# A change to a kernel

A Trainium2 kernel in raw Bass. Each change is traced through the code before it is run; then its result is given, and at the end why.

## The inputs

From the reference program:

~~~python
kernel_name = 'mk_prb_d1_jaxref_r8_114a4e'
~~~

The reference program's inputs, by name, type and shape:

~~~text
L0_attn_x: float32 [4, 512, 256]
L0_attn_wq: float32 [256, 2048]
L0_attn_w_down: float32 [256, 128]
L0_attn_w_up: float32 [128, 4096]
L0_attn_wo: float32 [2048, 256]
L0_ffn_gate_w: float32 [8, 256]
L0_ffn_w1: float32 [8, 256, 176]
L0_ffn_w2: float32 [8, 176, 256]
L0_ffn_w3: float32 [8, 256, 176]
L0_ffn_sw1: float32 [256, 176]
L0_ffn_sw2: float32 [176, 256]
L0_ffn_sw3: float32 [256, 176]
~~~

## The kernel

This version passes the check below. Parts that the changes do not touch are left out, as marked.

~~~python
from contextlib import ExitStack
import concourse.bass as bass
import numpy as np
from concourse import mybir
B, T, D = 4, 512, 256
H, DH, DL = 16, 128, 128
E, HID, TOP_K = 8, 176, 2
ROUTED_SCALE = 2.5
ROPE_BASE = 10000.0
EPS = 1e-5
SCALE = DH ** -0.5
P = 128
KD = D // P
NT = T // P
TT = B * NT
PAIRS = H // 2
HIDDEN = (E + 1) * HID
HTILES = -(-HIDDEN // P)
FPAIRS = -(-HTILES // 2)
SLOTS = H * B
BODY = 16
LOOPS = 3
LEAD = 3
CPARTS = 3
BIG = 1e30
# ... lines 26 to 30 left out
ALU = mybir.AluOpType
ACT = mybir.ActivationFunctionType
WQ, WK, WUV, WO = 0, 512, 768, 1024
ATTN_COLS = 1536
W1, W3, W2 = 0, 512, 1024
FFN_COLS = 1536
PT_AT = [0, 512, 896, 1152]
PR_AT = [0, 128, 384, 768]
PROBS = 1280
# ... lines 40 to 45 left out
def moe_attention_kernel(nc, x_d, attn_d, ffn_d, wdown_d, gate_d, cos_d, sin_d, mask_d, ident_d,
                         iota_d, sel_d, out_d):
    with ExitStack() as ctx:
        def sb(name, shape, dt=F32):
            return ctx.enter_context(nc.sbuf_tensor(name, shape, dt))
        def ps(name, shape):
            return ctx.enter_context(nc.psum_tensor(name, shape, F32))
        def sem(name):
            return ctx.enter_context(nc.semaphore(name))
        acc = sb("acc", [P, TT, D])
        xn_hi = sb("xn_hi", [P, KD, B * T], F32R)
        xn_lo = sb("xn_lo", [P, KD, B * T], F32R)
        ct_hi = sb("ct_hi", [P, B * T], F32R)
        ct_lo = sb("ct_lo", [P, B * T], F32R)
        c_hi = sb("c_hi", [P, TT, DL], F32R)
        c_lo = sb("c_lo", [P, TT, DL], F32R)
        combT = sb("combT", [CPARTS * (E + 1), B * T], BF16)
        cos_t = sb("cos_t", [P, T])
        sin_t = sb("sin_t", [P, T])
        mask = sb("mask", [P, T])
        ident = sb("ident", [P, P])
        raw_a = sb("raw_a", [P, ATTN_COLS])
        raw_f = sb("raw_f", [P, FFN_COLS])
        wa_hi = sb("wa_hi", [P, 2, WUV], F32R)
# ... lines 70 to 72 left out
        wf_hi = sb("wf_hi", [P, 2, FFN_COLS], F32R)
# ... lines 74 to 79 left out
        probs = sb("probs", [P, 2, PROBS])
# ... lines 81 to 84 left out
        th = sb("th", [P, T])
        act = sb("act", [P, T])
        g_hi = sb("g_hi", [P, T], F32R)
        g_lo = sb("g_lo", [P, T], F32R)
# ... lines 89 to 91 left out
        bn = sb("bn", [P, TT, 6])
        mv = sb("mv", [P, TT, 2])
        std = sb("std", [P, TT])
        rstd = sb("rstd", [P, 3, TT])
        gate_r = sb("gate_r", [P, KD, E])
        gate = sb("gate", [P, KD, 2 * E], F32R)
        iota = sb("iota", [P, E])
        top = sb("top", [P, TT, 8])
        topi = sb("topi", [P, TT, 8], U32)
        topf = sb("topf", [P, TT, 2])
        tsum = sb("tsum", [P, 2, TT])
        topw = sb("topw", [P, TT, 2])
        partb = sb("partb", [P, TT, CPARTS * (E + 1)], BF16)
        s_bank = [ps(f"scores{i}", [P, T]) for i in range(2)]
        pt_bank = ps("probs_t", [P, T])
        u_bank = ps("u_acc", [P, T])
        qk_bank = ps("qk_proj", [P, T])
        f_bank = ps("ffn", [P, T])
        out_bank = ps("out_acc", [P, NT, D])
        out_flat = out_bank[:, :, :].rearrange("p i d -> p (i d)")
        ld_x, ld_const = [sem(f"ld_x{b}") for b in range(B)], sem("ld_const")
        ld_a, ld_f = sem("ld_a"), sem("ld_f")
        st_out = sem("st_out")
        stats, var_ok, std_ok, rstd_ok = sem("stats"), sem("var_ok"), sem("std_ok"), sem("rstd_ok")
        xn_ok, xt_ok, xhi_ok, xlo_ok = sem("xn_ok"), sem("xt_ok"), sem("xhi_ok"), sem("xlo_ok")
        wd_hi_ok, wd_lo_ok = sem("wd_hi_ok"), sem("wd_lo_ok")
        ct_ok, craw_ok, cthi_ok, ctlo_ok = sem("ct_ok"), sem("craw_ok"), sem("cthi_ok"), sem("ctlo_ok")
        c_ok, chi_ok, clo_ok = sem("c_ok"), sem("chi_ok"), sem("clo_ok")
        logit_ok, lcopy_ok, sig_ok, tanh_ok = sem("logit_ok"), sem("lcopy_ok"), sem("sig_ok"), sem("tanh_ok")
        gate_step, part_ok, partT_ok, comb_ok = sem("gate_step"), sem("part_ok"), sem("partT_ok"), sem("comb_ok")
        wa_hi_ok, wa_lo_ok = sem("wa_hi_ok"), sem("wa_lo_ok")
        wf_hi_ok, wf_lo_ok = sem("wf_hi_ok"), sem("wf_lo_ok")
        m_ok, m_hi_ok, m_lo_ok = sem("m_ok"), sem("m_hi_ok"), sem("m_lo_ok")
# ... lines 125 to 130 left out
        d_done, y_done, out_free = sem("d_done"), sem("y_done"), sem("out_free")
        h_ok, tanh_h_ok, gated_ok = sem("h_ok"), sem("tanh_h_ok"), sem("gated_ok")
        up_ok, upm_ok, cw_ok, g_ok = sem("up_ok"), sem("upm_ok"), sem("cw_ok"), sem("g_ok")
        ghi_ok, glo_ok = sem("ghi_ok"), sem("glo_ok")
        scores_seen = sem("scores_seen")
        N_CONST = 7
        wd_hi = pt_hi[:, 0:D].rearrange("p (k n) -> p k n", k=KD)
        wd_lo = pt_lo[:, 0:D].rearrange("p (k n) -> p k n", k=KD)
        wd_r = th[:, 0:D].rearrange("p (k n) -> p k n", k=KD)
        xn = probs[:, :, 0:4 * D].rearrange("p a (t d) -> p a t d", d=D)
        craw = swapped
        score = th[:, D:].rearrange("p (t e) -> p t e", t=TT)
        comb = probs[:, :, 4 * D:4 * D + TT * (E + 1)].rearrange("p k (t e) -> p k t e", t=TT)
        part = act[:, 0:TT * CPARTS * (E + 1)].rearrange("p (t e) -> p t e", t=TT)
        def f32(ap):
            return ap.bitcast(F32)
        def need(eng, semaphore, value, fused=True):
            if isinstance(value, int):
                if value > 0:
                    eng.wait_ge(semaphore, value)
                return
            eng.wait_ge(semaphore, value)
            if not fused:
                eng.sem_inc(scores_seen)
        def run_slots(eng, slot):
            for s in range(-LEAD, 0):
                slot(0, s)
            with eng.Fori(0, LOOPS) as it:
                for s in range(BODY):
                    slot(it, s)
            for s in range(LOOPS * BODY, SLOTS):
                slot(0, s)
        def exists(it, m):
            return True if not isinstance(it, int) else 0 <= m < SLOTS
# ... lines 165 to 168 left out
        def at(it, per_slot, m):
            return it * (BODY * per_slot) + m * per_slot
        def pair_at(it, q):
            return it * 2 + q
# ... lines 173 to 177 left out
        block = ctx.enter_context(nc.Block())
        @block.sync
        def _(sp):
            sp.dma_start(ident[:, :], ident_d).then_inc(ld_const, 16)
            for b in range(B):
                sp.dma_start(acc[:, NT * b:NT * b + NT, :],
                             x_d[b].rearrange("(i p) d -> p i d", p=P)).then_inc(ld_x[b], 16)
            sp.dma_start(wd_r, wdown_d.rearrange("(k p) n -> p k n", p=P)).then_inc(ld_const, 16)
            sp.dma_start(gate_r[:, :, :], gate_d.rearrange("(k p) n -> p k n", p=P)).then_inc(ld_const, 16)
            sp.dma_start(iota[:, :], iota_d).then_inc(ld_const, 16)
            sp.dma_start(raw_a[:, :], attn_d[0]).then_inc(ld_a, 16)
            sp.dma_start(cos_t[:, :], cos_d).then_inc(ld_const, 16)
            sp.dma_start(sin_t[:, :], sin_d).then_inc(ld_const, 16)
            sp.dma_start(mask[:, :], mask_d).then_inc(ld_const, 16)
            sp.dma_start(raw_f[:, :], ffn_d[0]).then_inc(ld_f, 16)
            sp.dma_start(sel[:, 0, :], sel_d[0]).then_inc(ld_f, 16)
            def attn_weights(p):
                sp.wait_ge(wa_hi_ok, p + 1)
                sp.wait_ge(wa_lo_ok, p + 1)
                sp.wait_ge(m_ok, p + 1)
                sp.dma_start(raw_a[:, :], attn_d[bass.ds(p + 1, 1)].rearrange("a p n -> p (a n)")).then_inc(ld_a, 16)
            def ffn_weights(p, parity):
                sp.wait_ge(wf_hi_ok, p + 1)
                sp.wait_ge(wf_lo_ok, p + 1)
                sp.dma_start(raw_f[:, :], ffn_d[bass.ds(p + 1, 1)].rearrange("a p n -> p (a n)")).then_inc(ld_f, 16)
                sp.wait_ge(cw_ok, 8 * p + 1)
                sp.dma_start(sel[:, parity, :], sel_d[bass.ds(p + 1, 1)].rearrange("a p n -> p (a n)")).then_inc(ld_f, 16)
            with sp.Fori(0, LOOPS) as it:
                for q in range(2):
                    attn_weights(it * 2 + q)
                    ffn_weights(it * 2 + q, (q + 1) % 2)
            attn_weights(2 * LOOPS)
            for b in range(B):
                sp.wait_ge(out_free, 1 + B * (PAIRS - 1) + b + 1)
                sp.dma_start(out_d[b].rearrange("(i p) d -> p i d", p=P),
                             acc[:, NT * b:NT * b + NT, :]).then_inc(st_out, 16)
            sp.wait_ge(st_out, 16 * B)
        @block.tensor
        def _(pe):
            def product(out, pairs, start, stop, **kw):
                n = 0
                for (a_hi, a_lo), (b_hi, b_lo) in pairs:
                    for a, b in ((a_hi, b_hi), (a_hi, b_lo), (a_lo, b_hi)):
                        last = pe.matmul(out, a, b, start=start and n == 0,
                                         stop=stop and n == 3 * len(pairs) - 1, **kw)
                        n += 1
                return last
            def value_output(parity):
                for hp in range(2):
                    last = pe.matmul(qk_bank[:, hp * D:hp * D + D], raw_a[:, WUV + hp * DL:WUV + hp * DL + DL],
                                     raw_a[:, WO + hp * D:WO + hp * D + D], start=True, stop=True)
                last.then_inc(m_ok, 1)
            pe.wait_ge(ld_const, 16 * N_CONST)
            banks = [s_bank, [pt_bank, qk_bank]]
            for b in range(B):
                for i in range(NT):
# ... lines 234 to 244 left out
            for b in range(B):
                pe.wait_ge(xhi_ok, KD * (b + 1))
                pe.wait_ge(xlo_ok, KD * (b + 1))
                pe.wait_ge(cthi_ok, b) if b else None
                pe.wait_ge(ctlo_ok, b) if b else None
                product(u_bank[:, :], [((wd_hi[:, k, :], wd_lo[:, k, :]),
                                        (xn_hi[:, k, b * T:b * T + T], xn_lo[:, k, b * T:b * T + T]))
                                       for k in range(KD)], True, True).then_inc(ct_ok, 1)
                for i in range(NT):
                    t = NT * b + i
                    for n, (a, k) in enumerate((a, k) for a in (xn_hi, xn_lo) for k in range(KD)):
                        last = pe.matmul(f_bank[:, t * 2 * E:(t + 1) * 2 * E], a[:, k, t * P:t * P + P],
                                         gate[:, k, :], start=n == 0, stop=n == 3)
                last.then_inc(logit_ok, 1)
                pe.wait_ge(craw_ok, b + 1)
                if b:
                    pe.wait_ge(chi_ok, b)
                    pe.wait_ge(clo_ok, b)
                for i in range(NT):
                    last = pe.transpose(out_flat[:, i * P:i * P + P], craw[:, b % 2, i * P:i * P + P], ident[:, :])
                last.then_inc(c_ok, 1)
            pe.wait_ge(ld_a, 16)
            value_output(0)
            for b in range(B):
                pe.wait_ge(part_ok, 1)
                if b:
                    pe.wait_ge(comb_ok, b)
                for i in range(NT):
                    last = pe.transpose(out_flat[0:CPARTS * (E + 1), T + i * P:T + i * P + P],
                                        part[:, NT * b + i, :], ident[:, :])
                last.then_inc(partT_ok, 1)
            pe.wait_ge(comb_ok, B)
            pe.wait_ge(chi_ok, B)
            pe.wait_ge(clo_ok, B)
            pe.wait_ge(ctlo_ok, B)
            pe.wait_ge(m_hi_ok, 1)
            pe.wait_ge(m_lo_ok, 1)
            def where(m):
                return (m // 8) % 2, (m % 8) // 2, m % 2
            def x_of(b):
                return [(xn_hi[:, k, b * T:b * T + T], xn_lo[:, k, b * T:b * T + T]) for k in range(KD)]
# ... lines 286 to 304 left out
            def scores(it, m, i):
                if not exists(it, m):
                    return
                k = NT - 1 - i
                if k == 0:
                    need(pe, rhi_ok, at(it, 2, m + 1))
                    need(pe, rlo_ok, at(it, 2, m + 1))
                need(pe, exp_ok, at(it, 4, m) + k - 1)
                q, n = (m % 2, 0, slice(i * P, i * P + P)), (i + 1) * P
                product(s_bank[i % 2][:, 0:n],
                        [((qk_hi[:, q[0], 0, q[2]], qk_lo[:, q[0], 0, q[2]]),
                          (qk_hi[:, m % 2, 1, 0:n], qk_lo[:, m % 2, 1, 0:n]))], True, True).then_inc(score_ok, 1)
# ... lines 317 to 327 left out
            def weighted(it, m, j):
                if not exists(it, m):
                    return
                if j == 0:
                    need(pe, uhi_ok, at(it, 1, m))
                    need(pe, ulo_ok, at(it, 1, m))
                need(pe, ptlo_ok, at(it, 4, m) + j + 1)
                _, b, _ = where(m)
                t, a, n = NT * b + j, PT_AT[j], T - j * P
                last = product(u_bank[:, j * P:T], [((c_hi[:, t, :], c_lo[:, t, :]),
                                                     (pt_hi[:, a:a + n], pt_lo[:, a:a + n]))], j == 0, j == NT - 1)
                if j == NT - 1:
                    last.then_inc(u_ok, 1)
# ... lines 341 to 396 left out
            def slot(it, s):
                y, d = outputs(it, s)
                q, r = prep(it, s)
                transposes(it, s + 1, 0)
                if r == 4:
                    need(pe, m_hi_ok, pair_at(it, q) + 1)
                    need(pe, m_lo_ok, pair_at(it, q) + 1)
                project(it, s + 3, 0)
                combine(it, s)
                scores(it, s + 2, 3)
                weighted(it, s + 1, 0)
                transposes(it, s + 1, 1)
                d()
                scores(it, s + 2, 2)
                weighted(it, s + 1, 1)
                transposes(it, s + 1, 2)
                project(it, s + 3, 1)
                scores(it, s + 2, 1)
                hidden(it, s + 1, 0)
                weighted(it, s + 1, 2)
                transposes(it, s + 1, 3)
                scores(it, s + 2, 0)
                y()
                if r == 3:
                    need(pe, cosm_ok, at(it, 2, s + 4))
                    need(pe, ld_a, (pair_at(it, q) + 1) * 16)
                    value_output(q % 2)
                hidden(it, s + 1, 1)
                weighted(it, s + 1, 3)
            run_slots(pe, slot)
        @block.scalar
        def _(ac):
            def m_parts(p_count, parity):
                need(ac, m_ok, p_count)
                ac.activation(m_hi[:, parity, :], qk_bank[:, :], ACT.Copy).then_inc(m_hi_ok, 1)
            ac.wait_ge(ld_const, 16 * N_CONST)
            ac.activation(wd_hi, wd_r, ACT.Copy).then_inc(wd_hi_ok, 1)
            ac.activation(gate[:, :, 0:E], gate_r[:, :, :], ACT.Copy).then_inc(wd_hi_ok, 1)
            ac.wait_ge(var_ok, 1)
            ac.activation(std[:, :], rstd[:, 0, :], ACT.Sqrt).then_inc(std_ok, 1)
            banks = [s_bank, [pt_bank, qk_bank]]
            for b in range(B):
                ac.wait_ge(xt_ok, NT * (b + 1))
                for k in range(KD):
                    ac.activation(xn_hi[:, k, b * T:b * T + T], banks[b % 2][k][:, :], ACT.Copy).then_inc(xhi_ok, 1)
            for b in range(B):
                ac.wait_ge(ct_ok, b + 1)
                if b >= 2:
                    ac.wait_ge(c_ok, b - 1)
                ac.activation(craw[:, b % 2, :], u_bank[:, :], ACT.Copy).then_inc(craw_ok, 1)
                ac.activation(ct_hi[:, b * T:b * T + T], u_bank[:, :], ACT.Copy).then_inc(cthi_ok, 1)
                ac.wait_ge(c_ok, b + 1)
                ac.activation(c_hi[:, NT * b:NT * b + NT, :].rearrange("p i d -> p (i d)"),
                              out_flat[:, 0:T], ACT.Copy).then_inc(chi_ok, 1)
            ac.wait_ge(ld_a, 16)
            ac.activation(wa_hi[:, 0, :], raw_a[:, 0:WUV], ACT.Copy).then_inc(wa_hi_ok, 1)
            ac.wait_ge(ld_f, 32)
            ac.activation(wf_hi[:, 0, :], raw_f[:, :], ACT.Copy).then_inc(wf_hi_ok, 1)
            m_parts(1, 0)
            ac.wait_ge(logit_ok, B)
            ac.activation(score[:, :, :].rearrange("p t e -> p (t e)"), f_bank[:, 0:TT * 2 * E],
                          ACT.Copy).then_inc(lcopy_ok, 1)
            ac.wait_ge(sig_ok, 1)
            ac.activation(score[:, :, E:2 * E], score[:, :, 0:E], ACT.Tanh, scale=0.5).then_inc(tanh_ok, 1)
            for b in range(B):
                ac.wait_ge(partT_ok, b + 1)
                ac.activation(combT[:, b * T:b * T + T], out_flat[0:CPARTS * (E + 1), T:2 * T],
                              ACT.Copy).then_inc(comb_ok, 1)
            def swap(it, m, which):
                if not exists(it, m):
                    return
# ... lines 468 to 473 left out
            def rot_parts(it, m, which):
                if not exists(it, m):
                    return
                need(ac, rot_ok, at(it, 2, m) + which + 1)
                need(ac, score_ok, at(it, 4, m - 1))
                ac.activation(qk_hi[:, m % 2, which, :], rot[:, which, :], ACT.Copy).then_inc(rhi_ok, 1)
# ... lines 480 to 518 left out
            def weights(it, s):
                q, r = prep(it, s)
                if r not in (2, 3, 4):
                    return
                if r == 2:
                    need(ac, d_done, at(it, 1, 8 * (q - 1) + 2))
                    need(ac, ld_a, (pair_at(it, q) + 1) * 16)
                    ac.activation(wa_hi[:, q % 2, :], raw_a[:, 0:WUV], ACT.Copy).then_inc(wa_hi_ok, 1)
                if r == 3:
                    m_parts(pair_at(it, q) + 1, q % 2)
                if r == 4 and (not isinstance(it, int) or q < FPAIRS):
                    need(ac, ld_f, (pair_at(it, q) + 1) * 32)
                    ac.activation(wf_hi[:, q % 2, :], raw_f[:, :], ACT.Copy).then_inc(wf_hi_ok, 1)
            def slot(it, s):
                u_parts(it, s)
                pt_parts(it, s + 1, 0)
                swap(it, s + 3, 0)
                g_parts(it, s)
                exps(it, s + 2, 3)
                pt_parts(it, s + 1, 1)
                rot_parts(it, s + 3, 0)
                exps(it, s + 2, 2)
                pt_parts(it, s + 1, 2)
                swap(it, s + 3, 1)
                exps(it, s + 2, 1)
                tanh(it, s + 1)
                pt_parts(it, s + 1, 3)
                exps(it, s + 2, 0)
                weights(it, s)
                rot_parts(it, s + 3, 1)
            run_slots(ac, slot)
        @block.gpsimd
        def _(pool):
            def parts_of(p_count_a, parity):
                need(pool, wa_hi_ok, p_count_a)
                pool.tensor_tensor(wa_lo[:, parity, :], raw_a[:, 0:WUV], f32(wa_hi[:, parity, :]),
                                   ALU.subtract).then_inc(wa_lo_ok, 1)
            def ffn_parts(part_no, parity, p_count):
                need(pool, wf_hi_ok, p_count)
                c = slice(512 * part_no, 512 * part_no + 512)
                ins = pool.tensor_tensor(wf_lo[:, parity, c], raw_f[:, c], f32(wf_hi[:, parity, c]), ALU.subtract)
                if part_no == 2:
                    ins.then_inc(wf_lo_ok, 1)
            pool.wait_ge(ld_const, 16 * N_CONST)
            parts_of(1, 0)
            for n in range(3):
                ffn_parts(n, 0, 1)
            def sin_product(it, m, which):
                if not exists(it, m):
                    return
                need(pool, swap_ok, at(it, 2, m) + which + 1)
                pool.tensor_tensor(swapped[:, which, :], swapped[:, which, :], sin_t[:, :],
                                   ALU.mult).then_inc(sinm_ok, 1)
            def rot_parts(it, m, which):
                if not exists(it, m):
                    return
                need(pool, rhi_ok, at(it, 2, m) + which + 1)
                pool.tensor_tensor(qk_lo[:, m % 2, which, :], rot[:, which, :], f32(qk_hi[:, m % 2, which, :]),
                                   ALU.subtract).then_inc(rlo_ok, 1)
            def g_parts(it, m):
                f = ffn(it, m)
                if f is None:
                    return
                need(pool, ghi_ok, at(it, 1, f + 1))
                pool.tensor_tensor(g_lo[:, :], act[:, :], f32(g_hi[:, :]), ALU.subtract).then_inc(glo_ok, 1)
            def weights(it, s):
                q, r = prep(it, s)
                if r == 2:
                    parts_of(pair_at(it, q) + 1, q % 2)
                if r in (4, 5, 6) and (not isinstance(it, int) or q < FPAIRS):
                    ffn_parts(r - 4, q % 2, pair_at(it, q) + 1)
            def slot(it, s):
                sin_product(it, s + 3, 0)
                g_parts(it, s)
                rot_parts(it, s + 3, 0)
                sin_product(it, s + 3, 1)
                weights(it, s)
                rot_parts(it, s + 3, 1)
            run_slots(pool, slot)
        @block.vector
        def _(ve):
            steps = [0]
            def step(ins):
                steps[0] += 1
                ins.then_inc(gate_step, 1)
                ve.wait_ge(gate_step, steps[0])
            def flat(ap):
                return ap.rearrange("p t e -> p (t e)")
            ve.memset(comb[:, :, :, :], 0.5).then_inc(out_free, 1)
            for b in range(B):
                ve.wait_ge(ld_x[b], 16)
                for t in range(NT * b, NT * b + NT):
                    last = ve.bn_stats(bn[:, t, :], acc[:, t, :])
                last.then_inc(stats, 1)
                ve.wait_ge(stats, b + 1)
                for t in range(NT * b, NT * b + NT):
                    last = ve.bn_aggr(mv[:, t, :], bn[:, t, :])
            step(last)
            step(ve.tensor_scalar(rstd[:, 0, :], mv[:, :, 1], EPS, None, ALU.add))
            ve.nop().then_inc(var_ok, 1)
            ve.wait_ge(std_ok, 1)
            step(ve.reciprocal(rstd[:, 1, :], std[:, :]))
            step(ve.tensor_tensor(rstd[:, 2, :], rstd[:, 0, :], rstd[:, 1, :], ALU.mult))
            step(ve.tensor_tensor(rstd[:, 2, :], rstd[:, 2, :], rstd[:, 1, :], ALU.mult))
            step(ve.tensor_scalar(rstd[:, 2, :], rstd[:, 2, :], -0.5, 1.5, ALU.mult, ALU.add))
            step(ve.tensor_tensor(rstd[:, 0, :], rstd[:, 2, :], rstd[:, 1, :], ALU.mult))
            banks = [s_bank, [pt_bank, qk_bank]]
            def x_low(b):
                for k in range(KD):
                    ve.wait_ge(xhi_ok, KD * b + k + 1)
                    ve.tensor_tensor(xn_lo[:, k, b * T:b * T + T], banks[b % 2][k][:, :],
                                     f32(xn_hi[:, k, b * T:b * T + T]), ALU.subtract).then_inc(xlo_ok, 1)
            for b in range(B):
                for t in range(NT * b, NT * b + NT):
                    if t >= 8:
                        ve.wait_ge(xt_ok, t - 7)
                    ve.tensor_scalar(xn[:, t // 4 % 2, t % 4, :], acc[:, t, :], mv[:, t, 0:1], rstd[:, 0, t:t + 1],
                                     ALU.subtract, ALU.mult).then_inc(xn_ok, 1)
                if b >= 1:
                    x_low(b - 1)
            x_low(B - 1)
            ve.wait_ge(wd_hi_ok, 2)
            ve.tensor_tensor(wd_lo, wd_r, f32(wd_hi), ALU.subtract).then_inc(wd_lo_ok, 1)
            ve.tensor_tensor(gate[:, :, E:2 * E], gate_r[:, :, :], f32(gate[:, :, 0:E]),
                             ALU.subtract).then_inc(wd_lo_ok, 1)
            for b in range(B):
                ve.wait_ge(cthi_ok, b + 1)
                ve.tensor_tensor(ct_lo[:, b * T:b * T + T], u_bank[:, :], f32(ct_hi[:, b * T:b * T + T]),
                                 ALU.subtract).then_inc(ctlo_ok, 1)
                ve.wait_ge(chi_ok, b + 1)
                ve.tensor_tensor(flat(c_lo[:, NT * b:NT * b + NT, :]), out_flat[:, 0:T],
                                 f32(flat(c_hi[:, NT * b:NT * b + NT, :])), ALU.subtract).then_inc(clo_ok, 1)
            def m_parts(p_count, parity):
                need(ve, m_hi_ok, p_count)
                ve.tensor_tensor(m_lo[:, parity, :], qk_bank[:, :], f32(m_hi[:, parity, :]),
                                 ALU.subtract).then_inc(m_lo_ok, 1)
            m_parts(1, 0)
            ve.wait_ge(lcopy_ok, 1)
            ve.tensor_tensor(score[:, :, 0:E], score[:, :, 0:E], score[:, :, E:2 * E],
                             ALU.add).then_inc(sig_ok, 1)
            ve.wait_ge(tanh_ok, 1)
# ... lines 660 to 663 left out
            for t in range(TT):
                last = ve.max_index(topi[:, t, :], top[:, t, :], score[:, t, 0:E])
            step(last)
            step(ve.tensor_copy(topf[:, :, :], topi[:, :, 0:TOP_K]))
            step(ve.tensor_tensor(tsum[:, 0, :], top[:, :, 0], top[:, :, 1], ALU.add))
            step(ve.tensor_scalar(tsum[:, 0, :], tsum[:, 0, :], 1e-20, None, ALU.add))
            step(ve.reciprocal(tsum[:, 1, :], tsum[:, 0, :]))
            for k in range(TOP_K):
                last = ve.scalar_tensor_tensor(out=topw[:, :, k], in0=top[:, :, k], scalar=0.5 * ROUTED_SCALE,
                                               in1=tsum[:, 1, :], op0=ALU.mult, op1=ALU.mult)
            step(last)
            for t in range(TT):
                for k in range(TOP_K):
                    last = ve.tensor_scalar(comb[:, k, t, 0:E], iota[:, :], topf[:, t, k:k + 1],
                                            topw[:, t, k:k + 1], ALU.is_equal, ALU.mult)
            step(last)
            step(ve.tensor_tensor(comb[:, 0, :, 0:E], comb[:, 0, :, 0:E], comb[:, 1, :, 0:E], ALU.add))
            for n in range(CPARTS):
                c = slice(n * (E + 1), (n + 1) * (E + 1))
                step(ve.tensor_copy(partb[:, :, c], comb[:, 0, :, :]))
                step(ve.tensor_copy(part[:, :, c], partb[:, :, c]))
                step(ve.tensor_tensor(comb[:, 0, :, :], comb[:, 0, :, :], part[:, :, c], ALU.subtract))
            ve.nop().then_inc(part_ok, 1)
            def cos_product(it, m, which):
                if not exists(it, m):
                    return
                need(ve, swap_ok, at(it, 2, m) + which + 1)
                need(ve, rlo_ok, at(it, 2, m - 1) + which + 1)
                ve.tensor_tensor(rot[:, which, :], qk_bank[:, :], cos_t[:, :], ALU.mult).then_inc(cosm_ok, 1)
# ... lines 693 to 707 left out
            def invert_sum(it, m, i):
                if not exists(it, m):
                    return
                need(ve, exp_ok, at(it, 4, m) + NT - i)
                ve.reciprocal(rsum[:, m % 2, i:i + 1], sums[:, m % 2, i:i + 1]).then_inc(rsum_ok, 1)
            def normalise(it, m, i):
                if not exists(it, m):
                    return
                need(ve, rsum_ok, at(it, 4, m) + NT - i)
                a = probs[:, m % 2, PR_AT[i]:PR_AT[i] + (i + 1) * P]
                ve.tensor_scalar(a, a, rsum[:, m % 2, i:i + 1], None, ALU.mult).then_inc(prob_ok, 1)
# ... lines 719 to 757 left out
            def slot(it, s):
                q, r = prep(it, s)
                times_bank(it, s, up_ok, gated_ok, upm_ok)
                u_parts(it, s)
                pt_parts(it, s + 1, 0)
                times_bank(it, s, cw_ok, upm_ok, g_ok)
                row_max(it, s + 2, 3)
                cos_product(it, s + 3, 0)
                invert_sum(it, s + 2, 3)
                pt_parts(it, s + 1, 1)
                normalise(it, s + 2, 3)
                rotate(it, s + 3, 0)
                row_max(it, s + 2, 2)
                pt_parts(it, s + 1, 2)
                invert_sum(it, s + 2, 2)
                row_max(it, s + 2, 1)
                normalise(it, s + 2, 2)
                cos_product(it, s + 3, 1)
                invert_sum(it, s + 2, 1)
                gate_h(it, s + 1)
                normalise(it, s + 2, 1)
                pt_parts(it, s + 1, 3)
                row_max(it, s + 2, 0)
                rotate(it, s + 3, 1)
                invert_sum(it, s + 2, 0)
                add_out(it, s)
                normalise(it, s + 2, 0)
                if r == 3:
                    m_parts(pair_at(it, q) + 1, q % 2)
            run_slots(ve, slot)
# ... lines 788 to 809 left out
def _constants():
# ... lines 811 to 814 left out
    mask = np.zeros((P, T), np.float32)
    mask[:, T - P:] = np.where(np.arange(P)[:, None] >= np.arange(P)[None, :], 0.0, -BIG)
    iota = np.tile(np.arange(E, dtype=np.float32), (P, 1))
# ... lines 818 to 820 left out
    sel = np.where(np.tile(chosen, (CPARTS, 1)), bf16_one, np.uint16(0))
# ... lines 822 to 824 left out
def kernel(**inputs):
# ... lines 826 to 828 left out
    ins = {
        "x": np.ascontiguousarray(a["L0_attn_x"]),
        "attn": _pairs_of_heads(a["L0_attn_wq"], a["L0_attn_w_up"], a["L0_attn_wo"]),
        "ffn": _pairs_of_hidden(a["L0_ffn_w1"], a["L0_ffn_w3"], a["L0_ffn_w2"],
                                a["L0_ffn_sw1"], a["L0_ffn_sw3"], a["L0_ffn_sw2"]),
        "wdown": np.ascontiguousarray(a["L0_attn_w_down"]),
# ... lines 835 to 838 left out
    aps = {name: nc.dram_tensor(f"in_{name}", v.shape, mybir.dt.from_np(v.dtype), kind="ExternalInput").ap()
           for name, v in ins.items()}
    out = nc.dram_tensor("out", (B, T, D), F32, kind="ExternalOutput").ap()
# ... lines 842 to 846 left out
~~~

## The check

Each version is built for the chip and then run in the instruction-level simulator with its race detector on. The run must end, and the outputs must be finite and agree with the reference within bounds. A version can fail by a data race, a semaphore race, a deadlock, NaN or inf, wrong values, a read of memory that it has not written, or a refusal by the build. The simulator fills memory that was never written with NaN and refuses most reads of bytes that still belong to an earlier tile.

## Change 1, to the kernel above

~~~diff
--- before.py
+++ after.py
@@ -110,6 +110,7 @@
         out_bank = ps("out_acc", [P, NT, D])
         out_flat = out_bank[:, :, :].rearrange("p i d -> p (i d)")
         ld_x, ld_const = [sem(f"ld_x{b}") for b in range(B)], sem("ld_const")
+        ld_table = sem("ld_table")
         ld_a, ld_f = sem("ld_a"), sem("ld_f")
         st_out = sem("st_out")
         stats, var_ok, std_ok, rstd_ok = sem("stats"), sem("var_ok"), sem("std_ok"), sem("rstd_ok")
@@ -118,7 +119,7 @@
         ct_ok, craw_ok, cthi_ok, ctlo_ok = sem("ct_ok"), sem("craw_ok"), sem("cthi_ok"), sem("ctlo_ok")
         c_ok, chi_ok, clo_ok = sem("c_ok"), sem("chi_ok"), sem("clo_ok")
         logit_ok, lcopy_ok, sig_ok, tanh_ok = sem("logit_ok"), sem("lcopy_ok"), sem("sig_ok"), sem("tanh_ok")
-        gate_step, part_ok, partT_ok, comb_ok = sem("gate_step"), sem("part_ok"), sem("partT_ok"), sem("comb_ok")
+        gate_step, comb_step, top_ok, part_ok, partT_ok, comb_ok = sem("gate_step"), sem("comb_step"), sem("top_ok"), sem("part_ok"), sem("partT_ok"), sem("comb_ok")
         wa_hi_ok, wa_lo_ok = sem("wa_hi_ok"), sem("wa_lo_ok")
         wf_hi_ok, wf_lo_ok = sem("wf_hi_ok"), sem("wf_lo_ok")
         m_ok, m_hi_ok, m_lo_ok = sem("m_ok"), sem("m_hi_ok"), sem("m_lo_ok")
@@ -133,12 +134,13 @@
         up_ok, upm_ok, cw_ok, g_ok = sem("up_ok"), sem("upm_ok"), sem("cw_ok"), sem("g_ok")
         ghi_ok, glo_ok = sem("ghi_ok"), sem("glo_ok")
         scores_seen = sem("scores_seen")
-        N_CONST = 7
+        N_CONST, N_TABLE = 4, 3
         wd_hi = pt_hi[:, 0:D].rearrange("p (k n) -> p k n", k=KD)
         wd_lo = pt_lo[:, 0:D].rearrange("p (k n) -> p k n", k=KD)
         wd_r = th[:, 0:D].rearrange("p (k n) -> p k n", k=KD)
         xn = probs[:, :, 0:4 * D].rearrange("p a (t d) -> p a t d", d=D)
         craw = swapped
+        ct_banks = [u_bank, s_bank[0]]
         score = th[:, D:].rearrange("p (t e) -> p t e", t=TT)
         comb = probs[:, :, 4 * D:4 * D + TT * (E + 1)].rearrange("p k (t e) -> p k t e", t=TT)
         part = act[:, 0:TT * CPARTS * (E + 1)].rearrange("p (t e) -> p t e", t=TT)
@@ -152,8 +154,10 @@
             eng.wait_ge(semaphore, value)
             if not fused:
                 eng.sem_inc(scores_seen)
-        def run_slots(eng, slot):
+        def run_slots(eng, slot, before_last=None):
             for s in range(-LEAD, 0):
+                if s == -1 and before_last:
+                    before_last()
                 slot(0, s)
             with eng.Fori(0, LOOPS) as it:
                 for s in range(BODY):
@@ -178,17 +182,18 @@
         block = ctx.enter_context(nc.Block())
         @block.sync
         def _(sp):
-            sp.dma_start(ident[:, :], ident_d).then_inc(ld_const, 16)
             for b in range(B):
                 sp.dma_start(acc[:, NT * b:NT * b + NT, :],
                              x_d[b].rearrange("(i p) d -> p i d", p=P)).then_inc(ld_x[b], 16)
-            sp.dma_start(wd_r, wdown_d.rearrange("(k p) n -> p k n", p=P)).then_inc(ld_const, 16)
-            sp.dma_start(gate_r[:, :, :], gate_d.rearrange("(k p) n -> p k n", p=P)).then_inc(ld_const, 16)
-            sp.dma_start(iota[:, :], iota_d).then_inc(ld_const, 16)
+                if b == 0:
+                    sp.dma_start(ident[:, :], ident_d).then_inc(ld_const, 16)
+                    sp.dma_start(wd_r, wdown_d.rearrange("(k p) n -> p k n", p=P)).then_inc(ld_const, 16)
+                    sp.dma_start(gate_r[:, :, :], gate_d.rearrange("(k p) n -> p k n", p=P)).then_inc(ld_const, 16)
+                    sp.dma_start(iota[:, :], iota_d).then_inc(ld_const, 16)
             sp.dma_start(raw_a[:, :], attn_d[0]).then_inc(ld_a, 16)
-            sp.dma_start(cos_t[:, :], cos_d).then_inc(ld_const, 16)
-            sp.dma_start(sin_t[:, :], sin_d).then_inc(ld_const, 16)
-            sp.dma_start(mask[:, :], mask_d).then_inc(ld_const, 16)
+            sp.dma_start(cos_t[:, :], cos_d).then_inc(ld_table, 16)
+            sp.dma_start(sin_t[:, :], sin_d).then_inc(ld_table, 16)
+            sp.dma_start(mask[:, :], mask_d).then_inc(ld_table, 16)
             sp.dma_start(raw_f[:, :], ffn_d[0]).then_inc(ld_f, 16)
             sp.dma_start(sel[:, 0, :], sel_d[0]).then_inc(ld_f, 16)
             def attn_weights(p):
@@ -227,6 +232,13 @@
                     last = pe.matmul(qk_bank[:, hp * D:hp * D + D], raw_a[:, WUV + hp * DL:WUV + hp * DL + DL],
                                      raw_a[:, WO + hp * D:WO + hp * D + D], start=True, stop=True)
                 last.then_inc(m_ok, 1)
+            def latent_rows(b):
+                pe.wait_ge(craw_ok, b + 1)
+                if b:
+                    pe.wait_ge(clo_ok, b)
+                for i in range(NT):
+                    last = pe.transpose(out_flat[:, i * P:i * P + P], craw[:, b % 2, i * P:i * P + P], ident[:, :])
+                last.then_inc(c_ok, 1)
             pe.wait_ge(ld_const, 16 * N_CONST)
             banks = [s_bank, [pt_bank, qk_bank]]
             for b in range(B):
@@ -245,40 +257,37 @@
             for b in range(B):
                 pe.wait_ge(xhi_ok, KD * (b + 1))
                 pe.wait_ge(xlo_ok, KD * (b + 1))
-                pe.wait_ge(cthi_ok, b) if b else None
-                pe.wait_ge(ctlo_ok, b) if b else None
-                product(u_bank[:, :], [((wd_hi[:, k, :], wd_lo[:, k, :]),
-                                        (xn_hi[:, k, b * T:b * T + T], xn_lo[:, k, b * T:b * T + T]))
-                                       for k in range(KD)], True, True).then_inc(ct_ok, 1)
                 for i in range(NT):
                     t = NT * b + i
                     for n, (a, k) in enumerate((a, k) for a in (xn_hi, xn_lo) for k in range(KD)):
                         last = pe.matmul(f_bank[:, t * 2 * E:(t + 1) * 2 * E], a[:, k, t * P:t * P + P],
                                          gate[:, k, :], start=n == 0, stop=n == 3)
                 last.then_inc(logit_ok, 1)
-                pe.wait_ge(craw_ok, b + 1)
-                if b:
-                    pe.wait_ge(chi_ok, b)
-                    pe.wait_ge(clo_ok, b)
-                for i in range(NT):
-                    last = pe.transpose(out_flat[:, i * P:i * P + P], craw[:, b % 2, i * P:i * P + P], ident[:, :])
-                last.then_inc(c_ok, 1)
+                if b >= 2:
+                    pe.wait_ge(ctlo_ok, b - 1)
+                product(ct_banks[b % 2][:, :], [((wd_hi[:, k, :], wd_lo[:, k, :]),
+                                                 (xn_hi[:, k, b * T:b * T + T], xn_lo[:, k, b * T:b * T + T]))
+                                                for k in range(KD)], True, True).then_inc(ct_ok, 1)
+                if b >= 1:
+                    latent_rows(b - 1)
             pe.wait_ge(ld_a, 16)
             value_output(0)
-            for b in range(B):
-                pe.wait_ge(part_ok, 1)
-                if b:
-                    pe.wait_ge(comb_ok, b)
-                for i in range(NT):
-                    last = pe.transpose(out_flat[0:CPARTS * (E + 1), T + i * P:T + i * P + P],
-                                        part[:, NT * b + i, :], ident[:, :])
-                last.then_inc(partT_ok, 1)
-            pe.wait_ge(comb_ok, B)
+            latent_rows(B - 1)
             pe.wait_ge(chi_ok, B)
             pe.wait_ge(clo_ok, B)
             pe.wait_ge(ctlo_ok, B)
             pe.wait_ge(m_hi_ok, 1)
             pe.wait_ge(m_lo_ok, 1)
+            def combine_weights():
+                for b in range(B):
+                    pe.wait_ge(part_ok, 1)
+                    if b:
+                        pe.wait_ge(comb_ok, b)
+                    for i in range(NT):
+                        last = pe.transpose(out_flat[0:CPARTS * (E + 1), T + i * P:T + i * P + P],
+                                            part[:, NT * b + i, :], ident[:, :])
+                    last.then_inc(partT_ok, 1)
+                pe.wait_ge(comb_ok, B)
             def where(m):
                 return (m // 8) % 2, (m % 8) // 2, m % 2
             def x_of(b):
@@ -402,8 +411,8 @@
                     need(pe, m_hi_ok, pair_at(it, q) + 1)
                     need(pe, m_lo_ok, pair_at(it, q) + 1)
                 project(it, s + 3, 0)
+                scores(it, s + 2, 3)
                 combine(it, s)
-                scores(it, s + 2, 3)
                 weighted(it, s + 1, 0)
                 transposes(it, s + 1, 1)
                 d()
@@ -423,45 +432,53 @@
                     value_output(q % 2)
                 hidden(it, s + 1, 1)
                 weighted(it, s + 1, 3)
-            run_slots(pe, slot)
+            run_slots(pe, slot, combine_weights)
         @block.scalar
         def _(ac):
             def m_parts(p_count, parity):
                 need(ac, m_ok, p_count)
                 ac.activation(m_hi[:, parity, :], qk_bank[:, :], ACT.Copy).then_inc(m_hi_ok, 1)
+            def std_of(g):
+                ac.wait_ge(var_ok, g + 1)
+                ac.activation(std[:, 8 * g:8 * g + 8], rstd[:, 0, 8 * g:8 * g + 8], ACT.Sqrt).then_inc(std_ok, 1)
+            std_of(0)
+            std_of(1)
             ac.wait_ge(ld_const, 16 * N_CONST)
             ac.activation(wd_hi, wd_r, ACT.Copy).then_inc(wd_hi_ok, 1)
             ac.activation(gate[:, :, 0:E], gate_r[:, :, :], ACT.Copy).then_inc(wd_hi_ok, 1)
-            ac.wait_ge(var_ok, 1)
-            ac.activation(std[:, :], rstd[:, 0, :], ACT.Sqrt).then_inc(std_ok, 1)
             banks = [s_bank, [pt_bank, qk_bank]]
             for b in range(B):
                 ac.wait_ge(xt_ok, NT * (b + 1))
                 for k in range(KD):
                     ac.activation(xn_hi[:, k, b * T:b * T + T], banks[b % 2][k][:, :], ACT.Copy).then_inc(xhi_ok, 1)
+            def latent_rows(b):
+                ac.wait_ge(c_ok, b + 1)
+                ac.activation(c_hi[:, NT * b:NT * b + NT, :].rearrange("p i d -> p (i d)"),
+                              out_flat[:, 0:T], ACT.Copy).then_inc(chi_ok, 1)
             for b in range(B):
                 ac.wait_ge(ct_ok, b + 1)
                 if b >= 2:
                     ac.wait_ge(c_ok, b - 1)
-                ac.activation(craw[:, b % 2, :], u_bank[:, :], ACT.Copy).then_inc(craw_ok, 1)
-                ac.activation(ct_hi[:, b * T:b * T + T], u_bank[:, :], ACT.Copy).then_inc(cthi_ok, 1)
-                ac.wait_ge(c_ok, b + 1)
-                ac.activation(c_hi[:, NT * b:NT * b + NT, :].rearrange("p i d -> p (i d)"),
-                              out_flat[:, 0:T], ACT.Copy).then_inc(chi_ok, 1)
-            ac.wait_ge(ld_a, 16)
-            ac.activation(wa_hi[:, 0, :], raw_a[:, 0:WUV], ACT.Copy).then_inc(wa_hi_ok, 1)
-            ac.wait_ge(ld_f, 32)
-            ac.activation(wf_hi[:, 0, :], raw_f[:, :], ACT.Copy).then_inc(wf_hi_ok, 1)
-            m_parts(1, 0)
+                ac.activation(craw[:, b % 2, :], ct_banks[b % 2][:, :], ACT.Copy).then_inc(craw_ok, 1)
+                ac.activation(ct_hi[:, b * T:b * T + T], ct_banks[b % 2][:, :], ACT.Copy).then_inc(cthi_ok, 1)
+                if b >= 1:
+                    latent_rows(b - 1)
             ac.wait_ge(logit_ok, B)
             ac.activation(score[:, :, :].rearrange("p t e -> p (t e)"), f_bank[:, 0:TT * 2 * E],
                           ACT.Copy).then_inc(lcopy_ok, 1)
+            ac.wait_ge(ld_a, 16)
+            ac.activation(wa_hi[:, 0, :], raw_a[:, 0:WUV], ACT.Copy).then_inc(wa_hi_ok, 1)
+            m_parts(1, 0)
+            latent_rows(B - 1)
             ac.wait_ge(sig_ok, 1)
             ac.activation(score[:, :, E:2 * E], score[:, :, 0:E], ACT.Tanh, scale=0.5).then_inc(tanh_ok, 1)
-            for b in range(B):
-                ac.wait_ge(partT_ok, b + 1)
-                ac.activation(combT[:, b * T:b * T + T], out_flat[0:CPARTS * (E + 1), T:2 * T],
-                              ACT.Copy).then_inc(comb_ok, 1)
+            ac.wait_ge(ld_f, 32)
+            ac.activation(wf_hi[:, 0, :], raw_f[:, :], ACT.Copy).then_inc(wf_hi_ok, 1)
+            def combine_weights():
+                for b in range(B):
+                    ac.wait_ge(partT_ok, b + 1)
+                    ac.activation(combT[:, b * T:b * T + T], out_flat[0:CPARTS * (E + 1), T:2 * T],
+                                  ACT.Copy).then_inc(comb_ok, 1)
             def swap(it, m, which):
                 if not exists(it, m):
                     return
@@ -546,7 +563,7 @@
                 exps(it, s + 2, 0)
                 weights(it, s)
                 rot_parts(it, s + 3, 1)
-            run_slots(ac, slot)
+            run_slots(ac, slot, combine_weights)
         @block.gpsimd
         def _(pool):
             def parts_of(p_count_a, parity):
@@ -559,10 +576,32 @@
                 ins = pool.tensor_tensor(wf_lo[:, parity, c], raw_f[:, c], f32(wf_hi[:, parity, c]), ALU.subtract)
                 if part_no == 2:
                     ins.then_inc(wf_lo_ok, 1)
-            pool.wait_ge(ld_const, 16 * N_CONST)
+            pool.wait_ge(ld_table, 16 * N_TABLE)
             parts_of(1, 0)
-            for n in range(3):
-                ffn_parts(n, 0, 1)
+            def combine_weights():
+                steps = 0
+                def step(ins):
+                    nonlocal steps
+                    steps += 1
+                    ins.then_inc(comb_step, 1)
+                    pool.wait_ge(comb_step, steps)
+                for t in range(TT):
+                    if t == 0:
+                        pool.wait_ge(top_ok, 1)
+                    for k in range(TOP_K):
+                        last = pool.tensor_scalar(comb[:, k, t, 0:E], iota[:, :], topf[:, t, k:k + 1],
+                                                  topw[:, t, k:k + 1], ALU.is_equal, ALU.mult)
+                step(last)
+                step(pool.tensor_tensor(comb[:, 0, :, 0:E], comb[:, 0, :, 0:E], comb[:, 1, :, 0:E], ALU.add))
+                for n in range(CPARTS):
+                    c = slice(n * (E + 1), (n + 1) * (E + 1))
+                    step(pool.tensor_copy(partb[:, :, c], comb[:, 0, :, :]))
+                    step(pool.tensor_copy(part[:, :, c], partb[:, :, c]))
+                    if n < CPARTS - 1:
+                        step(pool.tensor_tensor(comb[:, 0, :, :], comb[:, 0, :, :], part[:, :, c], ALU.subtract))
+                pool.nop().then_inc(part_ok, 1)
+                for n in range(3):
+                    ffn_parts(n, 0, 1)
             def sin_product(it, m, which):
                 if not exists(it, m):
                     return
@@ -594,7 +633,7 @@
                 sin_product(it, s + 3, 1)
                 weights(it, s)
                 rot_parts(it, s + 3, 1)
-            run_slots(pool, slot)
+            run_slots(pool, slot, combine_weights)
         @block.vector
         def _(ve):
             steps = [0]
@@ -605,54 +644,70 @@
             def flat(ap):
                 return ap.rearrange("p t e -> p (t e)")
             ve.memset(comb[:, :, :, :], 0.5).then_inc(out_free, 1)
-            for b in range(B):
-                ve.wait_ge(ld_x[b], 16)
+            def variance(g):
+                for b in (2 * g, 2 * g + 1):
+                    ve.wait_ge(ld_x[b], 16)
+                    for t in range(NT * b, NT * b + NT):
+                        last = ve.bn_stats(bn[:, t, :], acc[:, t, :])
+                    last.then_inc(stats, 1)
+                    ve.wait_ge(stats, b + 1)
+                    for t in range(NT * b, NT * b + NT):
+                        last = ve.bn_aggr(mv[:, t, :], bn[:, t, :])
+                step(last)
+                ve.tensor_scalar(rstd[:, 0, 8 * g:8 * g + 8], mv[:, 8 * g:8 * g + 8, 1], EPS, None,
+                                 ALU.add).then_inc(var_ok, 1)
+            def inverse_std(g):
+                v, r, n = (rstd[:, k, 8 * g:8 * g + 8] for k in range(3))
+                ve.wait_ge(std_ok, g + 1)
+                step(ve.reciprocal(r, std[:, 8 * g:8 * g + 8]))
+                step(ve.tensor_tensor(n, v, r, ALU.mult))
+                step(ve.tensor_tensor(n, n, r, ALU.mult))
+                step(ve.tensor_scalar(n, n, -0.5, 1.5, ALU.mult, ALU.add))
+                step(ve.tensor_tensor(v, n, r, ALU.mult))
+            def normalised(b):
                 for t in range(NT * b, NT * b + NT):
-                    last = ve.bn_stats(bn[:, t, :], acc[:, t, :])
-                last.then_inc(stats, 1)
-                ve.wait_ge(stats, b + 1)
-                for t in range(NT * b, NT * b + NT):
-                    last = ve.bn_aggr(mv[:, t, :], bn[:, t, :])
-            step(last)
-            step(ve.tensor_scalar(rstd[:, 0, :], mv[:, :, 1], EPS, None, ALU.add))
-            ve.nop().then_inc(var_ok, 1)
-            ve.wait_ge(std_ok, 1)
-            step(ve.reciprocal(rstd[:, 1, :], std[:, :]))
-            step(ve.tensor_tensor(rstd[:, 2, :], rstd[:, 0, :], rstd[:, 1, :], ALU.mult))
-            step(ve.tensor_tensor(rstd[:, 2, :], rstd[:, 2, :], rstd[:, 1, :], ALU.mult))
-            step(ve.tensor_scalar(rstd[:, 2, :], rstd[:, 2, :], -0.5, 1.5, ALU.mult, ALU.add))
-            step(ve.tensor_tensor(rstd[:, 0, :], rstd[:, 2, :], rstd[:, 1, :], ALU.mult))
+                    if t >= 8:
+                        ve.wait_ge(xt_ok, t - 7)
+                    ve.tensor_scalar(xn[:, t // 4 % 2, t % 4, :], acc[:, t, :], mv[:, t, 0:1],
+                                     rstd[:, 0, t:t + 1], ALU.subtract, ALU.mult).then_inc(xn_ok, 1)
+            variance(0)
+            inverse_std(0)
+            normalised(0)
+            normalised(1)
+            variance(1)
+            inverse_std(1)
             banks = [s_bank, [pt_bank, qk_bank]]
             def x_low(b):
                 for k in range(KD):
                     ve.wait_ge(xhi_ok, KD * b + k + 1)
                     ve.tensor_tensor(xn_lo[:, k, b * T:b * T + T], banks[b % 2][k][:, :],
                                      f32(xn_hi[:, k, b * T:b * T + T]), ALU.subtract).then_inc(xlo_ok, 1)
-            for b in range(B):
-                for t in range(NT * b, NT * b + NT):
-                    if t >= 8:
-                        ve.wait_ge(xt_ok, t - 7)
-                    ve.tensor_scalar(xn[:, t // 4 % 2, t % 4, :], acc[:, t, :], mv[:, t, 0:1], rstd[:, 0, t:t + 1],
-                                     ALU.subtract, ALU.mult).then_inc(xn_ok, 1)
-                if b >= 1:
-                    x_low(b - 1)
-            x_low(B - 1)
+            x_low(0)
+            normalised(2)
+            x_low(1)
+            normalised(3)
             ve.wait_ge(wd_hi_ok, 2)
             ve.tensor_tensor(wd_lo, wd_r, f32(wd_hi), ALU.subtract).then_inc(wd_lo_ok, 1)
             ve.tensor_tensor(gate[:, :, E:2 * E], gate_r[:, :, :], f32(gate[:, :, 0:E]),
                              ALU.subtract).then_inc(wd_lo_ok, 1)
-            for b in range(B):
-                ve.wait_ge(cthi_ok, b + 1)
-                ve.tensor_tensor(ct_lo[:, b * T:b * T + T], u_bank[:, :], f32(ct_hi[:, b * T:b * T + T]),
-                                 ALU.subtract).then_inc(ctlo_ok, 1)
+            x_low(2)
+            x_low(3)
+            def latent_rows(b):
                 ve.wait_ge(chi_ok, b + 1)
                 ve.tensor_tensor(flat(c_lo[:, NT * b:NT * b + NT, :]), out_flat[:, 0:T],
                                  f32(flat(c_hi[:, NT * b:NT * b + NT, :])), ALU.subtract).then_inc(clo_ok, 1)
+            for b in range(B):
+                ve.wait_ge(cthi_ok, b + 1)
+                ve.tensor_tensor(ct_lo[:, b * T:b * T + T], ct_banks[b % 2][:, :],
+                                 f32(ct_hi[:, b * T:b * T + T]), ALU.subtract).then_inc(ctlo_ok, 1)
+                if b >= 1:
+                    latent_rows(b - 1)
             def m_parts(p_count, parity):
                 need(ve, m_hi_ok, p_count)
                 ve.tensor_tensor(m_lo[:, parity, :], qk_bank[:, :], f32(m_hi[:, parity, :]),
                                  ALU.subtract).then_inc(m_lo_ok, 1)
             m_parts(1, 0)
+            latent_rows(B - 1)
             ve.wait_ge(lcopy_ok, 1)
             ve.tensor_tensor(score[:, :, 0:E], score[:, :, 0:E], score[:, :, E:2 * E],
                              ALU.add).then_inc(sig_ok, 1)
@@ -664,26 +719,15 @@
             for t in range(TT):
                 last = ve.max_index(topi[:, t, :], top[:, t, :], score[:, t, 0:E])
             step(last)
-            step(ve.tensor_copy(topf[:, :, :], topi[:, :, 0:TOP_K]))
+            ve.tensor_copy(topf[:, :, :], topi[:, :, 0:TOP_K])
             step(ve.tensor_tensor(tsum[:, 0, :], top[:, :, 0], top[:, :, 1], ALU.add))
             step(ve.tensor_scalar(tsum[:, 0, :], tsum[:, 0, :], 1e-20, None, ALU.add))
             step(ve.reciprocal(tsum[:, 1, :], tsum[:, 0, :]))
             for k in range(TOP_K):
                 last = ve.scalar_tensor_tensor(out=topw[:, :, k], in0=top[:, :, k], scalar=0.5 * ROUTED_SCALE,
                                                in1=tsum[:, 1, :], op0=ALU.mult, op1=ALU.mult)
-            step(last)
-            for t in range(TT):
-                for k in range(TOP_K):
-                    last = ve.tensor_scalar(comb[:, k, t, 0:E], iota[:, :], topf[:, t, k:k + 1],
-                                            topw[:, t, k:k + 1], ALU.is_equal, ALU.mult)
-            step(last)
-            step(ve.tensor_tensor(comb[:, 0, :, 0:E], comb[:, 0, :, 0:E], comb[:, 1, :, 0:E], ALU.add))
-            for n in range(CPARTS):
-                c = slice(n * (E + 1), (n + 1) * (E + 1))
-                step(ve.tensor_copy(partb[:, :, c], comb[:, 0, :, :]))
-                step(ve.tensor_copy(part[:, :, c], partb[:, :, c]))
-                step(ve.tensor_tensor(comb[:, 0, :, :], comb[:, 0, :, :], part[:, :, c], ALU.subtract))
-            ve.nop().then_inc(part_ok, 1)
+            last.then_inc(top_ok, 1)
+            ve.wait_ge(ld_table, 16 * N_TABLE)
             def cos_product(it, m, which):
                 if not exists(it, m):
                     return
@@ -780,8 +824,8 @@
                 row_max(it, s + 2, 0)
                 rotate(it, s + 3, 1)
                 invert_sum(it, s + 2, 0)
+                normalise(it, s + 2, 0)
                 add_out(it, s)
-                normalise(it, s + 2, 0)
                 if r == 3:
                     m_parts(pair_at(it, q) + 1, q % 2)
             run_slots(ve, slot)
~~~

### Trace

1. Hunks in order.
- New semaphores `ld_table`, `comb_step`, `top_ok`.
- `N_CONST` 7 becomes 4, `N_TABLE` is 3, and `ct_banks = [u_bank, s_bank[0]]` is added.
- `run_slots` calls `before_last` ahead of slot -1.
- sync: load order changes, and cos, sin and mask count on `ld_table`.
- tensor: `latent_rows` lags one batch. The down projection writes `ct_banks[b % 2]`. `combine_weights` moves between slots -2 and -1. `scores` and `combine` swap places.
- scalar: Sqrt is split in two, the latent copies lag, and combine copies move between slots -2 and -1.
- gpsimd: waits `ld_table`, takes the `comb`/`partb`/`part` work before slot -1, then does the first `ffn_parts`.
- vector: statistics are split in halves, `x_low` is interleaved, the `comb` work is removed, `top_ok` is raised, `ld_table` is waited, and `add_out` moves after the last `normalise`.

2. Load counts. `ld_const` now has ident, wd_r, gate_r and iota: 4 x 16 = 64 = `16 * N_CONST`. `ld_table` has three: 48 = `16 * N_TABLE`. All waits ask for the full total, so no partial count is used. gpsimd reads `iota` without waiting on `ld_const`. Who orders it? `top_ok` comes from vector after `ve.wait_ge(wd_hi_ok, 2)`, and scalar raises that after `ac.wait_ge(ld_const, 64)`. That chain closes the iota read. `cos_product` comes after `ve.wait_ge(ld_table, 48)`, and `sin_product` after the pool wait.

3. Statistics. `variance(0)` takes batches 0 and 1, `stats` reaches 2, and the aggregate step closes before the `tensor_scalar` reads `mv`. `var_ok` is 1, `std_of(0)` writes columns 0:8, and `std_ok` is 1. `inverse_std(0)` then works on the same columns. The second half repeats with 2 and 2. Scalar places both Sqrt calls before its constant wait, and vector's `normalised(0)` and `normalised(1)` need `xt_ok` for no t below 8. No cycle appears. Each dependent arithmetic step has `gate_step`.

4. xn staging. `normalised(2)` has t = 8..11 and waits `xt_ok` 1..4. `normalised(3)` waits 5..8. The buffers are `t // 4 % 2`, so 2 reuses 0 and 3 reuses 1. `x_low(0)` and `x_low(1)` stand ahead of them, as a transpose into the reused banks may require. The PE transpose lines are left out, but the scalar reader `banks[b % 2][k]` and `x_low` show that batches 0 and 2 use `s_bank[0]` and `s_bank[1]`, and batches 1 and 3 use `pt_bank` and `qk_bank`.

5. Down projection at b = 0. PE waits `xhi_ok` 2 and `xlo_ok` 2, does the logits, and writes `u_bank`. Nothing from the xn transposes lives there, so this trip closes.

6. Down projection at b = 1. PE waits `xhi_ok` 4 and `xlo_ok` 4, does the logits, and writes `ct_banks[1] = s_bank[0]`. The `if b >= 2` wait does not apply. `latent_rows(0)` comes only after the product.
Who still reads `s_bank[0]`? All xn transposes precede this loop, so batch 2's k = 0 block sits in it. Scalar reads it with `xhi_ok` going 4 to 5. Vector reads it in `x_low(2)` with `xlo_ok` going 4 to 5. PE has waited for 4 of each, which covers batches 0 and 1 only.

7. Is another edge present? Vector's order is `x_low(1)`, `normalised(3)`, `wd_lo`, the gate low part, `x_low(2)`, `x_low(3)`. A PE wait for `wd_lo_ok` 2 would be met before `x_low(2)` starts. `xt_ok` is raised by PE itself, and `normalised(3)` precedes `x_low(2)`. So PE waits on vector work that is all earlier than the k = 0 read of batch 2. The transpose of batch 3 needs at most batch 1's banks released. The left-out transpose lines could hold another wait, but the printed loop waits for batch 2 only at b = 2 (`xhi_ok` 6, `xlo_ok` 6), after the overwrite. The matmul write and the `tensor_tensor` read of `banks[0][0]` have no order. The Trainium skill's PSUM page also says that TensorE and VectorE on one bank and quadrant together is a collision that the hardware does not arbitrate, and asks for a semaphore guard by bank.

8. Later trips. b = 2 writes `u_bank` after `ctlo_ok` 1. b = 3 writes `s_bank[0]` after `ctlo_ok` 2. The scalar copy precedes each vector subtract through `cthi_ok`, so those reuses close. `latent_rows` drops `chi_ok`, but `clo_ok` is raised after vector waited for `chi_ok`, which closes `out_flat`. `craw[:, b % 2]` is guarded by `c_ok >= b - 1`.

9. The moved combine work. `comb` is `probs[:, :, 1024:1168]`. `normalise(it, m, 3)` touches `probs[:, m % 2, 768:1280]`. On vector, slot -2 has s + 2 = 0, so head slot 0 rewrites `probs[:, 0, 768:1280]` before pool's `combine_weights`. Is pool early enough? Its slot -2 ends in `rot_parts(1, 1)`, needing `rhi_ok` 4. Scalar raises that from its slot -2 `rot_parts`, after `rot_ok` 4. Vector's `rotate(1, 1)`, whose body is left out, follows `normalise(0, 3)`; if it raises that count, pool builds `comb` after the probabilities were normalised.

10. Consequences. The 0.5 in column E of `comb[:, 0]`, from the opening memset, has been scaled at least, since `normalise` multiplies its bytes. Pool then writes routing weights and residues over row tile 3's probabilities. PE's `transposes(it, 0, 3)` follows in slot -1, after its `comb_ok` wait. Both the combine weights and that head's probabilities are therefore finite but wrong. The body of `exps` is left out, but the printed `normalise` is enough for the overlap. Ordered or not, this is a second fault.

11. Remaining places. `part` in `act` is read by PE before slot -1 on PE; the bodies that write `act` are left out. Pool touches only SBUF, so the bar on PSUM is met, and its steps wait `comb_step` 1, 2 and on, as the skill's GPSIMD page asks where cores could differ. The topf copy precedes the `top_ok` instruction on the in-order vector engine. Waits on `part_ok`, `partT_ok` and `comb_ok` form a chain pool, PE, scalar with no return edge to pool's combine, so no deadlock shows. The first `ffn_parts` precede slot -1's waits. `scores` and `combine` on PE, and `add_out` on vector, only change places; their bodies are left alone.

12. Ranking. The `s_bank[0]` reuse at b = 1 is met first, during the preamble: two engines touch one bank with no printed order, and the race detector should object whatever the timing. The `comb`/`probs` overlap would otherwise give wrong values later. The forecast is a data race on `s_bank[0]` between the batch 1 down projection and `x_low(2)`.

Verdict before the run: it fails with a data race (chance of passing: 4 in 100).

### Result

The version failed with a data race.

~~~text
PsumBankConflict: PSUM bank conflict (core 0): PE WRITE(scores0) and the earlier Activation READ(scores0) both use PSUM bank 0, partitions 0-31, and nothing orders them: the earlier instruction is Activation instruction #9 and engine PE is only synchronized with Activation instructions through #8.
Prior Instruction I-3790 : ACT Activation wait:S[xt_ok]>=12 out=[dt.float32r@xn_hi_set+1024:[[4096, 128], [1, 512]]] in=[dt.float32@scores0_set:[[512, 128], [1, 512]], 0, 1, 0] func=ActivationFunctionType.Copy  update:S[xhi_ok]++1
Current Instruction I-233 :  PE Matmult out=[dt.float32@scores0_set:[[512, 128], [1, 512]]] in=[dt.float32r@xn_hi_set+512:[[4096, 128], [1, 512]], dt.float32r@pt_hi_set:[[1280, 128], [1, 128]]] start_tensor_calc=True stop_tensor_calc=False tile_size=(128, 128) tile_position=(0, 0) 
~~~

## Trying a fix

Step 6 found it: PE's batch 1 product writes `scores0` after `xhi_ok` 4, while Activation #9, raising the fifth, reads batch 2. The repair can wait for 5 of `xhi_ok` and `xlo_ok`. Step 9's `comb` overlap also needs mending; `th` is idle then.

~~~diff
--- before.py
+++ after.py
@@ -143,5 +143,5 @@
         ct_banks = [u_bank, s_bank[0]]
         score = th[:, D:].rearrange("p (t e) -> p t e", t=TT)
-        comb = probs[:, :, 4 * D:4 * D + TT * (E + 1)].rearrange("p k (t e) -> p k t e", t=TT)
+        comb = th[:, 0:TOP_K * TT * (E + 1)].rearrange("p (k t e) -> p k t e", k=TOP_K, t=TT)
         part = act[:, 0:TT * CPARTS * (E + 1)].rearrange("p (t e) -> p t e", t=TT)
         def f32(ap):
@@ -264,4 +264,7 @@
                                          gate[:, k, :], start=n == 0, stop=n == 3)
                 last.then_inc(logit_ok, 1)
+                if b == 1:
+                    pe.wait_ge(xhi_ok, 2 * KD + 1)
+                    pe.wait_ge(xlo_ok, 2 * KD + 1)
                 if b >= 2:
                     pe.wait_ge(ctlo_ok, b - 1)
@@ -644,5 +647,5 @@
             def flat(ap):
                 return ap.rearrange("p t e -> p (t e)")
-            ve.memset(comb[:, :, :, :], 0.5).then_inc(out_free, 1)
+            ve.nop().then_inc(out_free, 1)
             def variance(g):
                 for b in (2 * g, 2 * g + 1):
@@ -720,4 +723,5 @@
                 last = ve.max_index(topi[:, t, :], top[:, t, :], score[:, t, 0:E])
             step(last)
+            ve.memset(comb[:, :, :, :], 0.5)
             ve.tensor_copy(topf[:, :, :], topi[:, :, 0:TOP_K])
             step(ve.tensor_tensor(tsum[:, 0, :], top[:, :, 0], top[:, :, 1], ALU.add))
~~~

Both readers of batch 2's first block now finish before PE overwrites `scores0`, and neither needs that product. `comb` takes 288 of `th`'s 512 columns; its memset follows the last reads of `wd_r` and `score`, and `top_ok` orders pool after it. The tanh that likely rewrites `th` needs PE's slot -1, after `comb_ok`. Left-out bodies and the moved `out_free` increment are the risk; a third hidden fault is possible, but a pass is likelier. Chance of passing: 77 in 100.

The patched version passed the check.

The run confirms that the patched version passes; it was not run on a chip. The two waits cure the `scores0` conflict, but give up overlap between the batch 1 product and batch 2's k = 0 reads. The idle second half of `out_flat` was another place for that product. The `comb` move, tested by no run alone, is not proven necessary; the try guessed at the left-out `tanh` body for what rewrites `th`.

## Why change 1 failed

The deciding rule comes from the message, and the Trainium skill's PSUM page agrees: engines that share a bank and quadrant need an order between them. Before the change the down projection wrote only `u_bank`, which held no xn transposes, so no wait for the last readers of batch 2 was needed. A chip is exposed to a collision, and to batch 2's values being overwritten before they are read.

The trace in hindsight. Step 6 decided it, with both readers and the right counts.

Step 12 blames "the batch 1 down projection and `x_low(2)`"; the reported pair is that projection and Activation's batch 2, k = 0 copy. The vector pair is equally unordered in the printed lines, but was not reported.

Step 4 says "`x_low(0)` and `x_low(1)` stand ahead of them"; `x_low(1)` comes after `normalised(2)`, ahead only of `normalised(3)`.

Steps 4, 6 and 7 leaned on left-out transpose lines; the message settles that no wait there ordered PE after that Activation copy.

The second fault of steps 9 and 10, `comb[:, 0]` over columns 1024:1168 inside row tile 3's 768:1280, rests partly on the left-out `rotate`. No run showed it: the first version stopped earlier, and the patched version lacks the overlap because `comb` lies in `th`.

To carry over. When a pipelined product gets a second PSUM bank borrowed from an earlier stage, count that stage's last readers on each engine and compare with the semaphore value that the first write into the bank waits for.
